# A change to a kernel

A Trainium2 kernel in Tile for eight cores. Each change is traced through the code before it is run; then its result is given, and at the end why.

## The inputs

From the reference program:

~~~python
kernel_name = 'mk_vit_tower_d1_tok_img1024_r4_d5178e'
~~~

The reference program's inputs, by name, type and shape, before any split over the cores:

~~~text
x: bfloat16 [4, 512, 256, 4]
L0_tok_weight: bfloat16 [256, 4]
L0_tok_weighted_sum: bfloat16 [256, 256]
L0_attn_qkv_w: bfloat16 [768, 256]
L0_attn_qkv_b: bfloat16 [768]
L0_attn_rpb: bfloat16 [16, 25]
L0_attn_proj_w: bfloat16 [256, 256]
L0_attn_proj_b: bfloat16 [256]
L0_ffn_controller: bfloat16 [256, 32, 4]
L0_ffn_f1: bfloat16 [256, 32, 4, 32]
L0_ffn_bias: bfloat16 [32, 4, 32]
L0_ffn_f2: bfloat16 [32, 4, 32, 256]
~~~

## The kernel

This version passes the check below.

~~~python
import numpy as np
import ml_dtypes
import concourse.bass as bass
from concourse import mybir
from concourse.libnrt import PhysicalAddress, get_dma_mask_from_physical, logical_to_physical_core_id
BF = mybir.dt.bfloat16
F32 = mybir.dt.float32
ACT = mybir.ActivationFunctionType
ALU = mybir.AluOpType
AX = mybir.AxisListType
NEG = -30000.0
def input_shard_spec():
    return {"x": (("core_a", "core_b"), None, None, None)}
def _f(ap, dims):
    return bass.AP(ap.tensor, ap.offset, [list(ap.ap[0])] + [list(d) for d in dims])
def _consts():
    bf = ml_dtypes.bfloat16
    p = np.arange(128)
    ident = np.eye(128, dtype=np.float32)
    flip = np.zeros((128, 128), np.float32)
    flip[p, (p // 32) * 32 + 31 - p % 32] = 1
    sumw = (p[:, None] // 32 == np.arange(64)[None, :] // 16).astype(np.float32)
    hm = ((p[:, None] // 16) % 4 == np.arange(128)[None, :] // 32).astype(np.float32)
    ca = np.concatenate([ident, flip, sumw, hm], axis=1).astype(bf)
    esel = np.zeros((128, 8, 128), np.float32)
    for s in range(8):
        for q in range(128):
            esel[16 * s + 4 * (q // 32) + q % 4, s, q] = 1
    gmask = ((p % 32) // 4)[:, None] == np.arange(256)[None, :] // 32
    tie = np.tile(np.linspace(0.0, 1e-6, 32).astype(np.float32), 8)
    hi = tie.astype(bf).astype(np.float32)
    tl = np.zeros((128, 128), np.float32)
    tr = np.zeros((128, 256), np.float32)
    tl[0:2] = 1
    tr[0] = hi
    tr[1] = tie - hi
    fbc = np.zeros((128, 128), np.float32)
    oneh = np.zeros((128, 32, 8, 4), np.float32)
    for t in range(32):
        oneh[t, t] = 1
    for e in range(4):
        fbc[32 + e] = np.where(p // 32 == e, 0.0, -1e30)
        oneh[32 + e, :, :, e] = 1
    cb = np.concatenate([esel.reshape(128, 1024), gmask, tl, tr, oneh.reshape(128, 1024)], axis=1).astype(bf)
    m = np.zeros((2, 128, 3, 44), np.float32)
    q = 31 - p % 32
    kk = np.arange(44)
    inter = (kk[None, :] >= q[:, None]) & (kk[None, :] <= q[:, None] + 12)
    k0 = kk - 6
    ni = np.maximum(q - 6, 0)
    start = (k0[None, :] >= ni[:, None]) & (k0[None, :] <= ni[:, None] + 12)
    k1 = 480 - 6 + kk
    ni = np.minimum(480 + q - 6, 512 - 13)
    end = (k1[None, :] >= ni[:, None]) & (k1[None, :] <= ni[:, None] + 12)
    for half in range(2):
        vs = [inter if half else start, inter, end if half else inter]
        for v in range(3):
            m[half, :, v] = np.where(vs[v], 0.0, NEG)
    return ca, cb, m.reshape(256, 132).astype(bf), fbc.astype(bf)
def kernel(tc, ins, outs):
    nc = tc.nc
    ins = {k: v[:] for k, v in ins.items()}
    out = outs[0][:]
    ca_np, cb_np, msk_np, fbc_np = _consts()
    ca_d = nc.inline_tensor(ca_np, name="ca_d")
    cb_d = nc.inline_tensor(cb_np, name="cb_d")
    msk_d = nc.inline_tensor(msk_np, name="msk_d")
    fbc_d = nc.inline_tensor(fbc_np, name="fbc_d")
    zero_d = nc.inline_tensor(np.zeros((1, 150), ml_dtypes.bfloat16), name="zero_d")
    pad_d = nc.dram_tensor("rpbpad", (1, 550), BF)
    with (
        tc.sbuf_pool(name="sb", bufs=1) as sb,
        tc.psum_pool(name="ph", bufs=1) as php,
        tc.psum_pool(name="ps", bufs=6) as psw,
    ):
        def T(shape, name, dt=BF, **k):
            return sb.tile(shape, dt, name=name, **k)
        def ps(shape, dt=F32):
            return psw.tile(shape, dt, name="w", tag="w")
        x2 = ins["x"].rearrange("b h i d -> (b h) (i d)")
        xo = [T([128, 1024], f"xo{t}") for t in range(2)]
        xh = T([32, 1024], "xh")
        ws = T([128, 2, 256], "ws")
        w4 = T([128, 2, 4], "w4")
        ca = T([128, 448], "ca")
        cb = T([128, 2688], "cb")
        msk = T([128, 132], "msk")
        qkvw = T([128, 6, 256], "qkvw")
        qkvb = T([128, 768], "qkvb")
        pjw = T([128, 2, 256], "pjw")
        pjb = T([128, 256], "pjb")
        ctl = T([128, 2, 128], "ctl")
        f1 = [T([128, 4096], f"f1_{t}") for t in range(2)]
        f2 = [T([128, 16, 256], f"f2_{t}") for t in range(2)]
        fbx = T([128, 128], "fbx")
        bias0 = T([128, 4, 44], "bias0")
        ones = T([128, 288], "ones")
        junk = T([128, 512], "junk")
        eps = T([128, 1], "eps", F32)
        ve = [T([128, 5, 4, 4, 16], f"ve{t}") for t in range(2)]
        pz = [[T([128, 8, 64], f"pz{t}{r}") for r in range(2)] for t in range(2)]
        every = [T([128, 7, 256], f"every{t}") for t in range(2)]
        def warm(n, cols=512, wk=None):
            wk = wk or ps([128, 512])
            for _ in range(n):
                nc.tensor.matmul(wk[:, 0:cols], lhsT=junk[:, 0:128], rhs=junk[:, 0:cols], start=True, stop=True)
        with tc.manual_schedule(engines={mybir.EngineType.PE, mybir.EngineType.Activation, mybir.EngineType.DVE, mybir.EngineType.Pool, mybir.EngineType.SP}):
            nc.vector.memset(junk[:], 0.0)
            nc.scalar.preload_act_table_set("natural_log_exp_and_others")
            nc.sync.dma_start(out=ca[:], in_=ca_d[:, :])
            nc.scalar.dma_start(out=w4[:], in_=ins["L0_tok_weight"].rearrange("(t p) d -> p t d", p=128))
            nc.scalar.dma_start(out=ws[:], in_=ins["L0_tok_weighted_sum"].rearrange("(t p) i -> p t i", p=128))
            nc.gpsimd.dma_start(out=pad_d[:, 75:475], in_=ins["L0_attn_rpb"].rearrange("h k -> (h k)").rearrange("(o k) -> o k", o=1))
            nc.gpsimd.dma_start(out=_f(pad_d[:, 0:1], [[475, 2], [1, 75]]), in_=_f(zero_d[:, 0:1], [[75, 2], [1, 75]]))
            pid = nc.sync.partition_id()
            half = nc.sync.snap(pid % 2)
            for t in range(2):
                nc.sync.dma_start(out=xo[t][:], in_=x2[bass.ds(half * 256 + t * 128, 128), :])
            nc.scalar.dma_start(out=xh[:], in_=x2[240:272, :])
            nc.sync.dma_start(out=qkvw[:], in_=ins["L0_attn_qkv_w"].rearrange("(t p) c -> p t c", p=128))
            nc.sync.dma_start(out=msk[:], in_=msk_d[bass.ds(half * 128, 128), :])
            for hp in range(4):
                nc.sync.dma_start(out=bias0[32 * hp:32 * hp + 32, :, :],
                                  in_=bass.AP(pad_d[:, :].tensor, hp * 25 + 50, [[1, 32], [100, 4], [1, 44]]))
            nc.sync.dma_start(out=pjw[:], in_=ins["L0_attn_proj_w"].rearrange("(t p) c -> p t c", p=128))
            nc.sync.dma_start(out=ctl[:], in_=ins["L0_ffn_controller"].rearrange("(t p) e s -> p t (e s)", p=128))
            nc.sync.dma_start(out=cb[:], in_=cb_d[:, :])
            nc.sync.dma_start(out=fbx[32:128, :], in_=fbc_d[32:128, :])
            nc.sync.dma_start(out=fbx[0:32, :], in_=ins["L0_ffn_bias"].rearrange("e s f -> (e s f)").rearrange("(t q) -> t q", q=128))
            f1d = ins["L0_ffn_f1"].rearrange("(t p) e s f -> p t (e s f)", p=128)
            f2d = ins["L0_ffn_f2"].rearrange("e s f d -> (e s f) d").rearrange("(t p) d -> p t d", p=128)
            for t in range(2):
                nc.sync.dma_start(out=f1[t][:], in_=f1d[:, t, :])
            for t in range(2):
                nc.sync.dma_start(out=f2[t][:], in_=f2d[:, 16 * t:16 * t + 16, :])
            warm(7)
            nc.vector.memset(eps[:], 1e-5)
            nc.vector.memset(ones[:], 0.0)
            nc.vector.memset(qkvb[:], 0.0)
            nc.vector.memset(pjb[:], 0.0)
            nc.vector.memset(ones[0:1, :], 1.0)
            nc.gpsimd.dma_start(out=qkvb[0:1, :], in_=ins["L0_attn_qkv_b"].rearrange("(o c) -> o c", o=1))
            nc.gpsimd.dma_start(out=pjb[0:1, :], in_=ins["L0_attn_proj_b"].rearrange("(o c) -> o c", o=1))
            for t in range(2):
                for r in range(2):
                    nc.gpsimd.memset(pz[t][r][:], 0.0)
            for t in range(2):
                nc.gpsimd.memset(ve[t][:], 0.0)
            bt = T([128, 2, 3, 2, 44], "bt")
            for r in range(2):
                for hf in range(2):
                    nc.gpsimd.tensor_tensor(out=bt[:, r, :, hf, :], in0=_f(bias0[:, 2 * hf + r, :], [[0, 3], [1, 44]]),
                                            in1=msk[:].rearrange("p (v k) -> p v k", v=3), op=ALU.add)
            ident = ca[:, 0:128]
            flip = ca[:, 128:256]
            sumw = ca[:, 256:320]
            esel = cb[:, 0:1024]
            gmask = cb[:, 1024:1280]
            tl = cb[:, 1280:1408]
            tr = cb[:, 1408:1664]
            oneh = cb[:, 1664:2688]
            def act(o, i, func=ACT.Copy, **k):
                nc.scalar.activation(out=o, in_=i, func=func, **k)
            def acopy(o, i):
                nc.scalar.copy(out=o, in_=i)
            def vcopy(o, i):
                nc.vector.tensor_copy(out=o, in_=i)
            h = [php.tile([128, 512], F32, name=f"h{t}") for t in range(2)]
            ht = [h[t][:, 0:256] for t in range(2)]
            w4f = T([128, 2, 4], "w4f", F32)
            wt = [T([128, 4, 256], f"wt{ih}") for ih in range(2)]
            xt = [T([128, 8, 128], f"xt{t}") for t in range(2)]
            xth = T([128, 8, 32], "xth")
            hn = [T([128, 256], f"hn{t}") for t in range(2)]
            hnh = T([32, 256], "hnh")
            qkvt = T([128, 2, 768], "qkvt")
            pjt = T([128, 2, 256], "pjt")
            hnt = T([128, 2, 256], "hnt")
            hnth = T([128, 2, 64], "hnth")
            kt = T([128, 2, 288], "kt")
            qe = [T([128, 2, 4, 4, 32], f"qe{t}") for t in range(2)]
            xn = [T([128, 256], f"xn{t}") for t in range(2)]
            xnt = [T([128, 2, 128], f"xnt{t}") for t in range(2)]
            pmT = T([128, 256], "pmT")
            pm = [T([128, 128], f"pm{t}") for t in range(2)]
            dt_ = T([128, 2, 8, 2, 64], "dt_")
            pe = [T([128, 8, 128], f"pe{t}") for t in range(2)]
            fo = [T([128, 256], f"fo{t}") for t in range(2)]
            it = [T([128, 8, 32], f"it{k}") for k in range(4)]
            inter = [T([128, 2, 256], f"inter{k}") for k in range(4)]
            def mm(o, l, r, start, stop, **k):
                nc.tensor.matmul(o, lhsT=l, rhs=r, start=start, stop=stop, skip_group_check=True, **k)
            def vmul(o, i, sc):
                nc.vector.tensor_scalar(out=o, in0=i, scalar1=sc, scalar2=None, op0=ALU.mult)
            def vrelu(o, i):
                nc.vector.tensor_scalar(out=o, in0=i, scalar1=0.0, scalar2=None, op0=ALU.max)
            def ln_stats(src, np_):
                st = sb.tile([np_, 6], F32, name="st", bufs=4)
                nc.vector.bn_stats(out=st[:], in_=src)
                return st
            def ln_aggr(st, np_):
                mvv = sb.tile([np_, 2], F32, name="mvv", bufs=4)
                nc.vector.bn_aggr(out=mvv[:], in_=st[:])
                return mvv
            def ln_rstd(mvv, np_):
                rs = sb.tile([np_, 2], F32, name="rs", bufs=4)
                act(rs[:, 0:1], mvv[:, 1:2], ACT.Ln, bias=eps[0:np_, :])
                act(rs[:, 1:2], rs[:, 0:1], ACT.Exp, scale=-0.5)
                return rs
            def ln_norm(dst, src, mvv, rs):
                nc.vector.tensor_scalar(out=dst, in0=src, scalar1=mvv[:, 0:1], scalar2=rs[:, 1:2], op0=ALU.subtract, op1=ALU.mult)
            def proj_bias(t):
                mm(ht[t], ones[:, 0:128], pjb[:], False, False)
            def chunk(src, c):
                ih, d = divmod(c, 4)
                return _f(src[:, 512 * ih + d:512 * ih + d + 1], [[4, 128]])
            def tok(dst, xt_):
                for c in range(8):
                    mm(dst, xt_[:, c, :], wt[c // 4][:, c % 4, :], c == 0, c == 7)
            def xtrans(t, cg):
                pt = ps([128, 4, 128], BF)
                for c in range(4):
                    nc.tensor.transpose(out=pt[:, c, :], in_=chunk(xo[t][:], 4 * cg + c), identity=ident)
                (acopy if t and not cg else vcopy)(xt[t][:, 4 * cg:4 * cg + 4, :], pt[:])
            vcopy(w4f[:], w4[:])
            dgs = [T([128, 4, 128], f"dg{oh}") for oh in range(2)]
            for oh in range(2):
                for d in range(4):
                    vmul(dgs[oh][:, d, :], ident, w4f[:, oh, d:d + 1])
            def wprod(oh, ih):
                pw = ps([128, 4, 128])
                mm(pw[:].rearrange("p a b -> p (a b)"), ws[:, oh, 128 * ih:128 * ih + 128], dgs[oh][:].rearrange("p a b -> p (a b)"), True, True)
                (vcopy if (oh, ih) == (0, 1) else acopy)(wt[ih][:, :, 128 * oh:128 * oh + 128], pw[:])
            for oh in range(2):
                for ih in range(2):
                    wprod(oh, ih)
            def hn_t(t):
                pt = ps([128, 2, 128], BF)
                for ch in range(2):
                    nc.tensor.transpose(out=pt[:, ch, :], in_=hn[t][:, 128 * ch:128 * ch + 128], identity=ident)
                (vcopy if t else acopy)(hnt[:, :, 128 * t:128 * t + 128], pt[:])
            qss = [T([128, 2, 128], f"qs{t}") for t in range(2)]
            def qproj(t):
                pq = ps([128, 2, 128])
                for hf in range(2):
                    for ch in range(2):
                        mm(pq[:, hf, :], qkvt[:, ch, 128 * hf:128 * hf + 128], hnt[:, ch, 128 * t:128 * t + 128], ch == 0, False)
                    mm(pq[:, hf, :], qkvb[:, 128 * hf:128 * hf + 128], ones[:, 0:128], False, True)
                return pq
            def qmask(t):
                nc.vector.tensor_tensor(out=qe[t][:].rearrange("p f b h q -> p (f b) h q"), in0=_f(qss[t][:, 0, 0:1], [[32, 8], [0, 4], [1, 32]]),
                                        in1=_f(ca[:, 320:321], [[0, 8], [32, 4], [1, 32]]), op=ALU.mult)
            xtrans(0, 0)
            xtrans(0, 1)
            pt = ps([128, 8, 32], BF)
            for c in range(8):
                nc.tensor.transpose(out=pt[:, c, :], in_=chunk(xh[:], c), identity=ident[0:32, 0:32])
            acopy(xth[:], pt[:])
            xtrans(1, 0)
            xtrans(1, 1)
            def qkvw_t(ch):
                pt = ps([128, 768], BF)
                for r in range(6):
                    nc.tensor.transpose(out=pt[:, 128 * r:128 * r + 128], in_=qkvw[:, r, 128 * ch:128 * ch + 128], identity=ident)
                return pt
            def score_bias(t):
                for r in range(2):
                    score_bias1(t, r)
            def score_bias1(t, r):
                ss = ps([128, 8, 44])[:]
                if True:
                    for n, (v, b0, nb) in enumerate([(0, 0, 1), (1, 1, 3)] if t == 0 else [(1, 0, 3), (2, 3, 1)]):
                        mm(ss[:, 2 * b0:2 * (b0 + nb), :], flip, _f(bt[:, r, v], [[0, nb], [44, 2], [1, 44]]), n == 0, False)
                    sm[t, r] = [ss, None]
            sm = {}
            tok(ht[0], xt[0])
            pq0 = qkvw_t(0)
            st0 = ln_stats(ht[0], 128)
            acopy(qkvt[:, 0, 0:256], pq0[:, 0:256])
            mv0 = ln_aggr(st0, 128)
            tok(ht[1], xt[1])
            rs0 = ln_rstd(mv0, 128)
            st1 = ln_stats(ht[1], 128)
            mv1 = ln_aggr(st1, 128)
            ln_norm(hn[0][:], ht[0], mv0, rs0)
            acopy(qkvt[:, 0, 256:768], pq0[:, 256:768])
            hh = ps([32, 256])
            tok(hh[:], xth)
            rs1 = ln_rstd(mv1, 128)
            ln_norm(hn[1][:], ht[1], mv1, rs1)
            sth = ln_stats(hh[:], 32)
            hn_t(0)
            pq1 = [ps([128, 256], BF), ps([128, 512], BF)]
            for r in range(6):
                nc.tensor.transpose(out=pq1[r >= 2][:, 128 * (r - 2 * (r >= 2)):128 * (r - 2 * (r >= 2)) + 128], in_=qkvw[:, r, 128:256], identity=ident)
            vcopy(qkvt[:, 1, 0:256], pq1[0][:])
            mvh = ln_aggr(sth, 32)
            acopy(qkvt[:, 1, 256:512], pq1[1][:, 0:256])
            score_bias1(0, 0)
            hn_t(1)
            score_bias1(0, 1)
            proj_bias(0)
            proj_bias(1)
            rsh = ln_rstd(mvh, 32)
            pq = qproj(0)
            act(qss[0][:], pq[:], scale=0.25)
            ln_norm(hnh[:], hh[:], mvh, rsh)
            nc.gpsimd.tensor_copy(out=_f(hnth[:, 0, 16:17], [[64, 2], [16, 2], [1, 16]]), in_=_f(hnt[:, 0, 0:1], [[256, 2], [240, 2], [1, 16]]))
            def kproj(dst, hf, src, start):
                for ch in range(2):
                    mm(dst, qkvt[:, ch, 256 + 128 * hf:384 + 128 * hf], src(ch), start and ch == 0, ch == 1)
            def vproj(t):
                vproj_out(t, vproj_mm(t))
            def vproj_mm(t):
                j0, nj = 5 * t, 5 - t
                pv = ps([128, 5, 64])
                for j in range(nj):
                    for ch in range(2):
                        for hp in range(4):
                            jj = j0 + j
                            src = hnth[:, ch, 4 * jj:4 * jj + 32] if jj in (0, 8) else hnt[:, ch, 32 * jj - 16:32 * jj + 16]
                            mm(pv[32 * hp:32 * hp + 32, j, :], src,
                               _f(qkvt[:, ch, 512 + 16 * hp:513 + 16 * hp], [[64, 4], [1, 16]]), ch == 0, False, tile_position=(0, 32 * hp))
                    for hp in range(4):
                        mm(pv[32 * hp:32 * hp + 32, j, :], ones[:, 0:32], _f(qkvb[:, 512 + 16 * hp:513 + 16 * hp], [[64, 4], [1, 16]]),
                           False, True, tile_position=(0, 32 * hp))
                return pv
            def vproj_out(t, pv):
                nj = 5 - t
                vs = T([128, 5, 64], "vs", bufs=2)
                acopy(vs[:, 0:nj, :], pv[:, 0:nj, :])
                for hp in range(4):
                    nc.gpsimd.tensor_copy(out=ve[t][32 * hp:32 * hp + 32, 0:nj, :, hp, :],
                                          in_=vs[32 * hp:32 * hp + 32, 0:nj, :].rearrange("p j (c d) -> p j c d", d=16))
                return vs
            def scores(t, bs):
                for b in bs:
                    for hf in range(2):
                        for r in range(2):
                            bg = 4 * t + b
                            mm(sm[t, r][0][:, 2 * b + hf, :], qe[t][64 * r:64 * r + 64, hf, b].rearrange("p a q -> p (a q)"),
                               kt[64 * r:64 * r + 64, hf, 32 * bg + 10:32 * bg + 54], False, b == bs[-1] and hf == 1)
            def rowmax(t, r):
                mx = T([128, 8], "mx", BF, bufs=4)
                nc.vector.tensor_reduce(out=mx[:], in_=sm[t, r][0], axis=AX.X, op=ALU.max, negate=True)
                sm[t, r][1] = mx
            def subm(t, r):
                s, mx = sm[t, r]
                mm(s.rearrange("p a b -> p (a b)"), ident, _f(mx[:], [[1, 8], [0, 44]]), False, True)
            def probs(t, r):
                act(pz[t][r][:, :, 10:54], sm[t, r][0], ACT.Exp)
                pTr = T([128, 8, 2, 32], "pT", bufs=4)
                nc.vector.transpose(out=pTr[:].rearrange("p a b q -> p (a b q)"), in_=pz[t][r][:].rearrange("p a b -> p (a b)"))
                pT[t, r] = pTr
            def sums(t):
                psm = [ps([128, 128]) for _ in range(2)]
                for r in range(2):
                    for hf in range(2):
                        for kb in range(2):
                            mm(psm[hf][64 * r:64 * r + 64].rearrange("p (b q) -> p b q", q=32), sumw, _f(pT[t, r][:, hf, kb, 0:1], [[128, 4], [1, 32]]), kb == 0, kb == 1)
                rl = T([128, 2, 128], "rl", F32, bufs=2)
                rc = T([128, 2, 128], "rc", F32, bufs=2)
                for hf in range(2):
                    act(rl[:, hf], psm[hf][:], ACT.Ln)
                for hf in range(2):
                    act(rc[:, hf], rl[:, hf], ACT.Exp, scale=-1.0)
                return rc
            def attend_mm(t, po, b):
                for hf in range(2):
                    for kb in range(2):
                        for r in range(2):
                            jj = 4 * t + b + kb
                            mm(po[64 * r:64 * r + 64, hf, 32 * b:32 * b + 32],
                               ve[jj // 5][:, jj % 5, 2 * hf + r].rearrange("p a d -> p (a d)"),
                               pT[t, r][:, 2 * b + hf, kb, :], kb == 0, kb == 1)
            def attend_out(t, po, rc):
                ot = T([128, 2, 128], "ot", bufs=2)
                for hf in range(2):
                    nc.vector.tensor_tensor(out=ot[:, hf], in0=po[:, hf], in1=rc[:, hf], op=ALU.mult)
                return ot
            def proj(t, ot):
                for hf in range(2):
                    mm(ht[t], ot[:, hf, :], pjt[:, hf, :], False, hf == 1)
            pqq = qproj(1)
            def kmain(hf):
                pk = h[hf][:, 256:512]
                kproj(pk, hf, lambda ch: hnt[:, ch, :], False)
                return pk
            pk0 = kmain(0)
            pt = ps([128, 2, 32], BF)
            for ch in range(2):
                nc.tensor.transpose(out=pt[:, ch, :], in_=hnh[:, 128 * ch:128 * ch + 128], identity=ident[0:32, 0:32])
            pk1 = kmain(1)
            qmask(0)
            act(qss[1][:], pqq[:], scale=0.25)
            acopy(kt[:, 0, 16:272], pk0)
            acopy(_f(hnth[:, 0, 0:1], [[64, 2], [48, 2], [1, 16]]), pt[:].rearrange("p c (s k) -> p c s k", k=16))
            acopy(kt[:, 1, 16:272], pk1)
            qmask(1)
            score_bias1(1, 0)
            pkh = ps([128, 2, 32])
            for hf in range(2):
                kproj(pkh[:, hf, :], hf, lambda ch: _f(hnth[:, ch, 0:1], [[48, 2], [1, 16]]), True)
            acopy(_f(kt[:, 0, 0:1], [[288, 2], [272, 2], [1, 16]]), pkh[:].rearrange("p c (s k) -> p c s k", k=16))
            score_bias1(1, 1)
            scores(0, (1, 2, 3))
            acopy(qkvt[:, 1, 512:768], pq1[1][:, 256:512])
            scores(0, (0,))
            scores(1, (0, 1, 2, 3))
            vproj(0)
            for t, r in ((0, 0), (0, 1), (1, 0), (1, 1)):
                rowmax(t, r)
            subm(0, 0)
            subm(0, 1)
            pv1 = vproj_mm(1)
            pT = {}
            probs(0, 0)
            probs(0, 1)
            vs1 = vproj_out(1, pv1)
            subm(1, 0)
            probs(1, 0)
            subm(1, 1)
            probs(1, 1)
            pt = ps([128, 2, 256], BF)
            for ch in range(2):
                for r in range(2):
                    nc.tensor.transpose(out=pt[:, ch, 128 * r:128 * r + 128], in_=pjw[:, r, 128 * ch:128 * ch + 128], identity=ident)
            acopy(pjt[:], pt[:])
            for t in range(2):
                nc.gpsimd.memset(every[t][:], 0.0)
            warm(1, 256)
            rc0 = sums(0)
            po0 = ps([128, 2, 128])
            for b in range(3):
                attend_mm(0, po0, b)
            attend_mm(0, po0, 3)
            ot0 = attend_out(0, po0, rc0)
            for hf in range(2):
                nc.vector.memset(h[hf][:, 256:512], 0.0)
            rc1 = sums(1)
            po1 = ps([128, 2, 128])
            for b in range(4):
                attend_mm(1, po1, b)
            proj(0, ot0)
            ot1 = attend_out(1, po1, rc1)
            st0 = ln_stats(ht[0], 128)
            mv0 = ln_aggr(st0, 128)
            bfull = [T([128, 256], f"bfull{k}") for k in range(2)]
            pb = [ps([128, 256]) for _ in range(2)]
            for k in range(2):
                mm(pb[k][:], fbx[:], oneh[:, 512 + 256 * k:768 + 256 * k], True, True)
                acopy(bfull[k][:], pb[k][:])
            rs0 = ln_rstd(mv0, 128)
            proj(1, ot1)
            warm(5, 256)
            st1 = ln_stats(ht[1], 128)
            mv1 = ln_aggr(st1, 128)
            rs1 = ln_rstd(mv1, 128)
            ln_norm(xn[0][:], ht[0], mv0, rs0)
            def xn_t(t):
                pt = [ps([128, 128], BF) for _ in range(2)]
                for ch in range(2):
                    nc.tensor.transpose(out=pt[ch][:], in_=xn[t][:, 128 * ch:128 * ch + 128], identity=ident)
                for ch in range(2):
                    (vcopy if t and ch else acopy)(xnt[t][:, ch, :], pt[ch][:])
            def route_tie():
                pl = ps([128, 4, 32])
                mm(pl[:].rearrange("p g t -> p (g t)"), tl, tr[:, 0:128], True, False)
                return pl
            def route_mm(t, pl):
                for ch in range(2):
                    mm(pl[:].rearrange("p g t -> p (g t)"), ctl[:, ch, :], xnt[t][:, ch, :], False, ch == 1)
            def route_out(t, pl):
                lm = T([128, 4], "lm", F32, bufs=2)
                nc.vector.tensor_reduce(out=lm[:], in_=pl[:], axis=AX.X, op=ALU.max)
                nc.vector.tensor_tensor(out=pmT[:, 128 * t:128 * t + 128].rearrange("p (g t) -> p g t", t=32), in0=pl[:], in1=_f(lm[:], [[1, 4], [0, 32]]), op=ALU.is_equal)
            def pm_t(t):
                nc.tensor.transpose(out=pmt[t][:], in_=pmT[:, 128 * t:128 * t + 128], identity=ident)
                acopy(pm[t][:], pmt[t][:])
            pds = {}
            def dispatch(t):
                for r in range(4):
                    low = t == 1 and r >= 2
                    pds[t, r] = pd = h[r - 2][:, 256:512].rearrange("p (d e) -> p d e", d=2) if low else W[4 * t + r][:, 0:256].rearrange("p (d e) -> p d e", d=2)
                    for d in range(2):
                        mm(pd[:, d, :], xn[t][32 * r:32 * r + 32, 128 * d:128 * d + 128], pm[t][32 * r:32 * r + 32, :], not low, True, tile_position=(32 * r, 0))
            def dt_out(t, r, eng, hs=(0, 1)):
                for_all = len(hs) == 2
                o = dt_[:, :, 4 * t + r] if for_all else dt_[:, hs[0], 4 * t + r]
                i = pds[t, r].rearrange("p d (h e) -> p h d e", h=2)
                eng(o, i if for_all else i[:, hs[0]])
            place = {(0, q): (q, 1) for q in range(4)} | {(1, 0): (4, 1), (1, 1): (5, 1), (1, 2): (0, 0), (1, 3): (1, 0)}
            def pps(t, q):
                b, u = place[t, q]
                return W[b][:, 256 * u:256 * u + 256].rearrange("p (j c) -> p j c", j=2)
            def expand(t, q, js=(0, 1)):
                for j in js:
                    s8 = 2 * q + j
                    mm(pps(t, q)[:, j, :], esel[:, 128 * s8:128 * s8 + 128], pmT[:, 128 * t:128 * t + 128], True, True)
            def expand_out(t, q):
                nc.vector.tensor_tensor(out=pe[t][:, 2 * q:2 * q + 2, :], in0=pps(t, q), in1=_f(gmask[:, 128 * t:128 * t + 1], [[0, 2], [1, 128]]), op=ALU.mult)
            xn_t(0)
            ln_norm(xn[1][:], ht[1], mv1, rs1)
            pl0 = route_tie()
            pl1 = route_tie()
            warm(2, 256)
            xn_t(1)
            route_mm(0, pl0)
            wk = ps([128, 512])
            warm(1, 256, wk)
            route_out(0, pl0)
            route_mm(1, pl1)
            warm(2, 256, wk)
            pmt = [ps([128, 128], BF) for _ in range(2)]
            W = [ps([128, 512]) for _ in range(6)]
            ipos = [W_[:, 0:256] for W_ in (W[4], W[5])] + [h[hf][:, 256:512] for hf in range(2)]
            def inner_bias(k):
                if k < 2:
                    mm(ipos[k], fbx[:], oneh[:, 256 * k:256 * k + 256], True, False)
                else:
                    acopy(ipos[k], bfull[k - 2][:])
            def inner(k):
                pi = ipos[k].rearrange("p (a b) -> p a b", b=32)
                for i in range(8):
                    ti = 8 * k + i
                    for d in range(2):
                        mm(pi[:, i, :], f1[d][:, 128 * ti:128 * ti + 128], _f(dt_[:, ti // 16, 0, d, 4 * (ti % 16):4 * (ti % 16) + 1], [[128, 8], [1, 4]]), False, i == 7 and d == 1)
                act(it[k][:], pi, ACT.Relu)
            opos = [(W[0], W[0]), (W[2], W[2]), (W[1], W[1]), (W[3], W[4])]
            def outer(k):
                for k2 in range(2):
                    u = k2 if k < 3 else 0
                    for c in range(4):
                        ti = 8 * k + 4 * k2 + c
                        mm(opos[k][k2][32 * c:32 * c + 32, 256 * u:256 * u + 256], it[k][:, 4 * k2 + c, :], f2[ti // 16][:, ti % 16, :], True, True, tile_position=(0, 32 * c))
            def combine(t, k):
                for s8 in (2 * k, 2 * k + 1):
                    mm(ht[t], pe[t][:, s8, :], inter[k][:, s8 % 2, :], False, s8 == 7)
            pm_t(0)
            route_out(1, pl1)
            for q in range(3):
                expand(0, q)
            expand(0, 3, (0,))
            pm_t(1)
            expand(0, 3, (1,))
            dispatch(0)
            dispatch(1)
            expand(1, 0)
            expand(1, 1)
            dt_out(0, 0, acopy)
            dt_out(0, 1, vcopy)
            dt_out(0, 2, acopy, (0,))
            dt_out(0, 3, vcopy, (0,))
            expand(1, 2)
            expand(1, 3)
            dt_out(1, 2, acopy, (0,))
            dt_out(1, 3, vcopy, (0,))
            dt_out(1, 0, acopy)
            dt_out(1, 1, vcopy, (0,))
            dt_out(0, 2, acopy, (1,))
            dt_out(1, 1, vcopy, (1,))
            dt_out(1, 2, acopy, (1,))
            dt_out(0, 3, vcopy, (1,))
            dt_out(1, 3, acopy, (1,))
            inner_bias(0)
            inner_bias(2)
            inner_bias(3)
            inner(0)
            inner_bias(1)
            inner(1)
            for t, q in ((0, 0), (1, 2), (0, 2), (0, 1), (1, 3), (0, 3), (1, 0)):
                expand_out(t, q)
            for k in range(2, 4):
                inner(k)
            for k in range(4):
                outer(k)
            for k in range(3):
                (vcopy if k == 1 else acopy)(inter[k][:].rearrange("p j c -> p (j c)"), opos[k][0][:])
            vcopy(inter[3][:, 0], W[3][:, 0:256])
            acopy(inter[3][:, 1], W[4][:, 0:256])
            expand_out(1, 1)
            for k in range(4):
                combine(0, k)
            acopy(fo[0][:], ht[0])
            for k in range(4):
                combine(1, k)
            vcopy(fo[1][:], ht[1])
        with tc.collective(replica_groups=[list(range(8))], shared_outs=[every[0][:], every[1][:]], sems=2) as cc:
            for arm in tc.SwitchCoreId([mybir.EngineType.Pool]):
                rank = arm.logical % 8
                if rank:
                    dst = PhysicalAddress.from_phys(
                        logical_to_physical_core_id(arm.logical - rank, arm.node_id_4), node_id=arm.node_id_4)
                    for t in range(2):
                        cc.remote_dma(every[t][:, rank - 1, :], fo[t][:], remote_sem=cc.sems[t], pid=dst.pnc, routing_id=dst.rid,
                                      dma_engine_mask=get_dma_mask_from_physical(arm.pa.phys, dst.phys))
                else:
                    base = arm.logical
                    cc.wait_entry_barrier(synchronizes=[every[0][:], every[1][:]])
                    for t in range(2):
                        n = 0
                        for r in range(1, 8):
                            src = logical_to_physical_core_id(base + r, arm.node_id_4)
                            n += bin(get_dma_mask_from_physical(src, arm.pa.phys)).count("1")
                        cc.wait_inc(cc.sems[t], n, acquire=[every[t][:]])
        of = out.rearrange("b h d -> (b h) d").rearrange("(r t p) d -> p t r d", p=128, t=2)
        with tc.manual_schedule(engines={mybir.EngineType.SP}):
            for t in range(2):
                nc.sync.dma_start(out=of[:, t, 0], in_=fo[t][:])
            nc.sync.dma_start(out=of[:, 0, 1:8], in_=every[0][:])
        nc.scalar.dma_start(out=of[:, 1, 1:8], in_=every[1][:])
~~~

## The check

Each version is built for the chip and then run in the instruction-level simulator with its race detector on. The run must end, and the outputs must be finite and agree with the reference within bounds. A version can fail by a data race, a semaphore race, a deadlock, NaN or inf, wrong values, a read of memory that it has not written, or a refusal by the build. The simulator fills memory that was never written with NaN and refuses most reads of bytes that still belong to an earlier tile. Tile gives a tile its slot at its first write; tiles of one tag take their slots in the order in which the code first writes them, while other ready work may be reordered; a deadlock over slots is found when the kernel is built.

## Change 1, to the kernel above

~~~diff
--- before.py
+++ after.py
@@ -56,16 +56,32 @@
         vs = [inter if half else start, inter, end if half else inter]
         for v in range(3):
             m[half, :, v] = np.where(vs[v], 0.0, NEG)
-    return ca, cb, m.reshape(256, 132).astype(bf), fbc.astype(bf)
+    m1 = np.zeros((2, 128, 2, 28), np.float32)
+    q = 15 - p % 16
+    kk = np.arange(28)
+    inter = (kk[None, :] >= q[:, None]) & (kk[None, :] <= q[:, None] + 12)
+    k1 = 496 - 6 + kk
+    ni = np.minimum(496 + q - 6, 512 - 13)
+    end = (k1[None, :] >= ni[:, None]) & (k1[None, :] <= ni[:, None] + 12)
+    for half in range(2):
+        for v, ok in enumerate([inter, end if half else inter]):
+            m1[half, :, v] = np.where(ok, 0.0, NEG)
+    msk = np.concatenate([m.reshape(256, 132), m1.reshape(256, 56)], axis=1).astype(bf)
+    flip1 = np.zeros((128, 128), np.float32)
+    flip1[p, (p // 16) * 16 + 15 - p % 16] = 1
+    hm1 = (p[:, None] // 16 == 4 * ((p[None, :] // 16) % 2) + p[None, :] // 32).astype(np.float32)
+    cc1 = np.concatenate([flip1, hm1], axis=1).astype(bf)
+    return ca, cb, msk, fbc.astype(bf), cc1
 def kernel(tc, ins, outs):
     nc = tc.nc
     ins = {k: v[:] for k, v in ins.items()}
     out = outs[0][:]
-    ca_np, cb_np, msk_np, fbc_np = _consts()
+    ca_np, cb_np, msk_np, fbc_np, cc_np = _consts()
     ca_d = nc.inline_tensor(ca_np, name="ca_d")
     cb_d = nc.inline_tensor(cb_np, name="cb_d")
     msk_d = nc.inline_tensor(msk_np, name="msk_d")
     fbc_d = nc.inline_tensor(fbc_np, name="fbc_d")
+    cc_d = nc.inline_tensor(cc_np, name="cc_d")
     zero_d = nc.inline_tensor(np.zeros((1, 150), ml_dtypes.bfloat16), name="zero_d")
     pad_d = nc.dram_tensor("rpbpad", (1, 550), BF)
     with (
@@ -84,7 +100,9 @@
         w4 = T([128, 2, 4], "w4")
         ca = T([128, 448], "ca")
         cb = T([128, 2688], "cb")
-        msk = T([128, 132], "msk")
+        msk = T([128, 188], "msk")
+        cc1 = T([128, 256], "cc1")
+        bias1 = T([128, 2, 28], "bias1")
         qkvw = T([128, 6, 256], "qkvw")
         qkvb = T([128, 768], "qkvb")
         pjw = T([128, 2, 256], "pjw")
@@ -97,8 +115,10 @@
         ones = T([128, 288], "ones")
         junk = T([128, 512], "junk")
         eps = T([128, 1], "eps", F32)
-        ve = [T([128, 5, 4, 4, 16], f"ve{t}") for t in range(2)]
-        pz = [[T([128, 8, 64], f"pz{t}{r}") for r in range(2)] for t in range(2)]
+        hnth = T([128, 2, 64], "hnth")
+        ve = [T([128, 5 + 3 * t, 4, 4, 16], f"ve{t}") for t in range(2)]
+        pz = [T([128, 8, 64], f"pz{r}") for r in range(2)]
+        pz1 = T([128, 16, 32], "pzb")
         every = [T([128, 7, 256], f"every{t}") for t in range(2)]
         def warm(n, cols=512, wk=None):
             wk = wk or ps([128, 512])
@@ -122,6 +142,11 @@
             for hp in range(4):
                 nc.sync.dma_start(out=bias0[32 * hp:32 * hp + 32, :, :],
                                   in_=bass.AP(pad_d[:, :].tensor, hp * 25 + 50, [[1, 32], [100, 4], [1, 44]]))
+            nc.sync.dma_start(out=cc1[:], in_=cc_d[:, :])
+            for hp in range(4):
+                for h2 in range(2):
+                    nc.sync.dma_start(out=bias1[32 * hp + 16 * h2:32 * hp + 16 * h2 + 16, :, :],
+                                      in_=bass.AP(pad_d[:, :].tensor, hp * 25 + h2 * 100 + 66, [[1, 16], [200, 2], [1, 28]]))
             nc.sync.dma_start(out=pjw[:], in_=ins["L0_attn_proj_w"].rearrange("(t p) c -> p t c", p=128))
             nc.sync.dma_start(out=ctl[:], in_=ins["L0_ffn_controller"].rearrange("(t p) e s -> p t (e s)", p=128))
             nc.sync.dma_start(out=cb[:], in_=cb_d[:, :])
@@ -141,16 +166,19 @@
             nc.vector.memset(ones[0:1, :], 1.0)
             nc.gpsimd.dma_start(out=qkvb[0:1, :], in_=ins["L0_attn_qkv_b"].rearrange("(o c) -> o c", o=1))
             nc.gpsimd.dma_start(out=pjb[0:1, :], in_=ins["L0_attn_proj_b"].rearrange("(o c) -> o c", o=1))
-            for t in range(2):
-                for r in range(2):
-                    nc.gpsimd.memset(pz[t][r][:], 0.0)
+            for z in (pz[0], pz[1], pz1, hnth):
+                nc.gpsimd.memset(z[:], 0.0)
             for t in range(2):
                 nc.gpsimd.memset(ve[t][:], 0.0)
             bt = T([128, 2, 3, 2, 44], "bt")
             for r in range(2):
                 for hf in range(2):
                     nc.gpsimd.tensor_tensor(out=bt[:, r, :, hf, :], in0=_f(bias0[:, 2 * hf + r, :], [[0, 3], [1, 44]]),
-                                            in1=msk[:].rearrange("p (v k) -> p v k", v=3), op=ALU.add)
+                                            in1=msk[:, 0:132].rearrange("p (v k) -> p v k", v=3), op=ALU.add)
+            bt1 = T([128, 2, 2, 28], "bt1")
+            for hf in range(2):
+                nc.gpsimd.tensor_tensor(out=bt1[:, :, hf, :], in0=_f(bias1[:, hf, :], [[0, 2], [1, 28]]),
+                                        in1=msk[:, 132:188].rearrange("p (v k) -> p v k", v=2), op=ALU.add)
             ident = ca[:, 0:128]
             flip = ca[:, 128:256]
             sumw = ca[:, 256:320]
@@ -176,9 +204,8 @@
             qkvt = T([128, 2, 768], "qkvt")
             pjt = T([128, 2, 256], "pjt")
             hnt = T([128, 2, 256], "hnt")
-            hnth = T([128, 2, 64], "hnth")
             kt = T([128, 2, 288], "kt")
-            qe = [T([128, 2, 4, 4, 32], f"qe{t}") for t in range(2)]
+            qe = [T([128, 2, 4, 4, 32], "qe0"), T([128, 2, 8, 8, 16], "qe1")]
             xn = [T([128, 256], f"xn{t}") for t in range(2)]
             xnt = [T([128, 2, 128], f"xnt{t}") for t in range(2)]
             pmT = T([128, 256], "pmT")
@@ -250,6 +277,9 @@
             def qmask(t):
                 nc.vector.tensor_tensor(out=qe[t][:].rearrange("p f b h q -> p (f b) h q"), in0=_f(qss[t][:, 0, 0:1], [[32, 8], [0, 4], [1, 32]]),
                                         in1=_f(ca[:, 320:321], [[0, 8], [32, 4], [1, 32]]), op=ALU.mult)
+            def qmask1(eng, n0, n1):
+                eng.tensor_tensor(out=qe[1][:].rearrange("p f b h q -> p (f b) h q")[:, n0:n1], in0=_f(qss[1][:].rearrange("p f q -> p (f q)")[:, 16 * n0:16 * n0 + 1], [[16, n1 - n0], [0, 8], [1, 16]]),
+                                  in1=_f(cc1[:, 128:129], [[0, n1 - n0], [16, 8], [1, 16]]), op=ALU.mult)
             xtrans(0, 0)
             xtrans(0, 1)
             pt = ps([128, 8, 32], BF)
@@ -263,9 +293,11 @@
                 for r in range(6):
                     nc.tensor.transpose(out=pt[:, 128 * r:128 * r + 128], in_=qkvw[:, r, 128 * ch:128 * ch + 128], identity=ident)
                 return pt
-            def score_bias(t):
-                for r in range(2):
-                    score_bias1(t, r)
+            def score_bias16():
+                ss = ps([128, 16, 28])
+                for n, (v, b0, nb) in enumerate([(0, 0, 7), (1, 7, 1)]):
+                    mm(ss[:, 2 * b0:2 * (b0 + nb), :], cc1[:, 0:128], _f(bt1[:, v, 0, 0:1], [[0, nb], [28, 2], [1, 28]]), n == 0, False)
+                sm[1] = [ss[:], None]
             def score_bias1(t, r):
                 ss = ps([128, 8, 44])[:]
                 if True:
@@ -298,6 +330,7 @@
             acopy(qkvt[:, 1, 256:512], pq1[1][:, 0:256])
             score_bias1(0, 0)
             hn_t(1)
+            vcopy(qkvt[:, 1, 512:768], pq1[1][:, 256:512])
             score_bias1(0, 1)
             proj_bias(0)
             proj_bias(1)
@@ -305,34 +338,29 @@
             pq = qproj(0)
             act(qss[0][:], pq[:], scale=0.25)
             ln_norm(hnh[:], hh[:], mvh, rsh)
-            nc.gpsimd.tensor_copy(out=_f(hnth[:, 0, 16:17], [[64, 2], [16, 2], [1, 16]]), in_=_f(hnt[:, 0, 0:1], [[256, 2], [240, 2], [1, 16]]))
+            nc.gpsimd.tensor_copy(out=hnth[:, :, 32:56], in_=hnt[:, :, 232:256])
+            nc.gpsimd.tensor_copy(out=hnth[:, :, 16:32], in_=hnt[:, :, 0:16])
             def kproj(dst, hf, src, start):
                 for ch in range(2):
                     mm(dst, qkvt[:, ch, 256 + 128 * hf:384 + 128 * hf], src(ch), start and ch == 0, ch == 1)
-            def vproj(t):
-                vproj_out(t, vproj_mm(t))
-            def vproj_mm(t):
-                j0, nj = 5 * t, 5 - t
-                pv = ps([128, 5, 64])
-                for j in range(nj):
+            def vproj_mm(t, js, pv):
+                for j in js:
+                    if t == 0:
+                        src = [hnth[:, ch, 0:32] if j == 0 else hnt[:, ch, 32 * j - 16:32 * j + 16] for ch in range(2)]
+                    else:
+                        src = [hnth[:, ch, 32:64] if j == 7 else hnt[:, ch, 120 + 16 * j:152 + 16 * j] for ch in range(2)]
                     for ch in range(2):
                         for hp in range(4):
-                            jj = j0 + j
-                            src = hnth[:, ch, 4 * jj:4 * jj + 32] if jj in (0, 8) else hnt[:, ch, 32 * jj - 16:32 * jj + 16]
-                            mm(pv[32 * hp:32 * hp + 32, j, :], src,
+                            mm(pv[32 * hp:32 * hp + 32, j, :], src[ch],
                                _f(qkvt[:, ch, 512 + 16 * hp:513 + 16 * hp], [[64, 4], [1, 16]]), ch == 0, False, tile_position=(0, 32 * hp))
                     for hp in range(4):
                         mm(pv[32 * hp:32 * hp + 32, j, :], ones[:, 0:32], _f(qkvb[:, 512 + 16 * hp:513 + 16 * hp], [[64, 4], [1, 16]]),
                            False, True, tile_position=(0, 32 * hp))
-                return pv
-            def vproj_out(t, pv):
-                nj = 5 - t
-                vs = T([128, 5, 64], "vs", bufs=2)
-                acopy(vs[:, 0:nj, :], pv[:, 0:nj, :])
-                for hp in range(4):
-                    nc.gpsimd.tensor_copy(out=ve[t][32 * hp:32 * hp + 32, 0:nj, :, hp, :],
-                                          in_=vs[32 * hp:32 * hp + 32, 0:nj, :].rearrange("p j (c d) -> p j c d", d=16))
-                return vs
+            vs = [T([128, 5 + 3 * t, 64], f"vs{t}") for t in range(2)]
+            def vexp(t, hp, eng):
+                eng(ve[t][32 * hp:32 * hp + 32, :, :, hp, :], vs[t][32 * hp:32 * hp + 32].rearrange("p j (c d) -> p j c d", d=16))
+            def gcopy(o, i):
+                nc.gpsimd.tensor_copy(out=o, in_=i)
             def scores(t, bs):
                 for b in bs:
                     for hf in range(2):
@@ -348,16 +376,19 @@
                 s, mx = sm[t, r]
                 mm(s.rearrange("p a b -> p (a b)"), ident, _f(mx[:], [[1, 8], [0, 44]]), False, True)
             def probs(t, r):
-                act(pz[t][r][:, :, 10:54], sm[t, r][0], ACT.Exp)
+                act(pz[r][:, :, 10:54], sm[t, r][0], ACT.Exp)
                 pTr = T([128, 8, 2, 32], "pT", bufs=4)
-                nc.vector.transpose(out=pTr[:].rearrange("p a b q -> p (a b q)"), in_=pz[t][r][:].rearrange("p a b -> p (a b)"))
+                nc.vector.transpose(out=pTr[:].rearrange("p a b q -> p (a b q)"), in_=pz[r][:].rearrange("p a b -> p (a b)"))
                 pT[t, r] = pTr
             def sums(t):
                 psm = [ps([128, 128]) for _ in range(2)]
                 for r in range(2):
                     for hf in range(2):
-                        for kb in range(2):
-                            mm(psm[hf][64 * r:64 * r + 64].rearrange("p (b q) -> p b q", q=32), sumw, _f(pT[t, r][:, hf, kb, 0:1], [[128, 4], [1, 32]]), kb == 0, kb == 1)
+                        if t == 0:
+                            for kb in range(2):
+                                mm(psm[hf][64 * r:64 * r + 64].rearrange("p (b q) -> p b q", q=32), sumw, _f(pT[t, r][:, hf, kb, 0:1], [[128, 4], [1, 32]]), kb == 0, kb == 1)
+                        else:
+                            mm(psm[hf][64 * r:64 * r + 64].rearrange("p (b q) -> p b q", q=16), sumw, _f(pT[1][:, 0, hf, r, 0:1], [[64, 8], [1, 16]]), True, True)
                 rl = T([128, 2, 128], "rl", F32, bufs=2)
                 rc = T([128, 2, 128], "rc", F32, bufs=2)
                 for hf in range(2):
@@ -365,14 +396,38 @@
                 for hf in range(2):
                     act(rc[:, hf], rl[:, hf], ACT.Exp, scale=-1.0)
                 return rc
-            def attend_mm(t, po, b):
+            def attend_mm(po, b):
                 for hf in range(2):
                     for kb in range(2):
                         for r in range(2):
-                            jj = 4 * t + b + kb
                             mm(po[64 * r:64 * r + 64, hf, 32 * b:32 * b + 32],
-                               ve[jj // 5][:, jj % 5, 2 * hf + r].rearrange("p a d -> p (a d)"),
-                               pT[t, r][:, 2 * b + hf, kb, :], kb == 0, kb == 1)
+                               ve[0][:, b + kb, 2 * hf + r].rearrange("p a d -> p (a d)"),
+                               pT[0, r][:, 2 * b + hf, kb, :], kb == 0, kb == 1)
+            def scores16():
+                for b in range(8):
+                    for hf in range(2):
+                        bg = 8 + b
+                        mm(sm[1][0][:, 2 * b + hf, :], qe[1][:, hf, b].rearrange("p a q -> p (a q)"),
+                           kt[:, hf, 16 * bg + 10:16 * bg + 38], False, b == 7 and hf == 1)
+            def rowmax16():
+                mx = T([128, 16], "mx1", BF)
+                nc.vector.tensor_reduce(out=mx[:], in_=sm[1][0], axis=AX.X, op=ALU.max, negate=True)
+                sm[1][1] = mx
+            def subm16():
+                s, mx = sm[1]
+                mm(s.rearrange("p a b -> p (a b)"), ident, _f(mx[:], [[1, 16], [0, 28]]), False, True)
+            def probs16():
+                act(pz1[:, :, 2:30], sm[1][0], ACT.Exp)
+                pTr = T([128, 8, 2, 2, 16], "pT1")
+                nc.vector.transpose(out=pTr[:].rearrange("p b f a q -> p (b f a q)"), in_=pz1[:].rearrange("p a b -> p (a b)"))
+                pT[1] = pTr
+            def attend16(po):
+                for b in range(8):
+                    for hf in range(2):
+                        for r in range(2):
+                            mm(po[64 * r:64 * r + 64, hf, 16 * b:16 * b + 16],
+                               ve[1][:, b, 2 * hf + r].rearrange("p a d -> p (a d)"),
+                               pT[1][:, b, hf, r, :], True, True)
             def attend_out(t, po, rc):
                 ot = T([128, 2, 128], "ot", bufs=2)
                 for hf in range(2):
@@ -394,53 +449,62 @@
             qmask(0)
             act(qss[1][:], pqq[:], scale=0.25)
             acopy(kt[:, 0, 16:272], pk0)
-            acopy(_f(hnth[:, 0, 0:1], [[64, 2], [48, 2], [1, 16]]), pt[:].rearrange("p c (s k) -> p c s k", k=16))
+            acopy(_f(hnth[:, 0, 8:9], [[64, 2], [48, 2], [1, 8]]), _f(pt[:, 0, 8:9], [[32, 2], [8, 2], [1, 8]]))
             acopy(kt[:, 1, 16:272], pk1)
-            qmask(1)
-            score_bias1(1, 0)
-            pkh = ps([128, 2, 32])
+            qmask1(nc.vector, 0, 12)
+            qmask1(nc.gpsimd, 12, 16)
+            score_bias16()
+            pkh = ps([128, 2, 16])
             for hf in range(2):
-                kproj(pkh[:, hf, :], hf, lambda ch: _f(hnth[:, ch, 0:1], [[48, 2], [1, 16]]), True)
-            acopy(_f(kt[:, 0, 0:1], [[288, 2], [272, 2], [1, 16]]), pkh[:].rearrange("p c (s k) -> p c s k", k=16))
-            score_bias1(1, 1)
+                kproj(pkh[:, hf, :], hf, lambda ch: _f(hnth[:, ch, 8:9], [[48, 2], [1, 8]]), True)
+            acopy(_f(kt[:, 0, 8:9], [[288, 2], [264, 2], [1, 8]]), pkh[:].rearrange("p c (s k) -> p c s k", k=8))
             scores(0, (1, 2, 3))
-            acopy(qkvt[:, 1, 512:768], pq1[1][:, 256:512])
             scores(0, (0,))
-            scores(1, (0, 1, 2, 3))
-            vproj(0)
-            for t, r in ((0, 0), (0, 1), (1, 0), (1, 1)):
-                rowmax(t, r)
+            pv0 = ps([128, 5, 64])
+            vproj_mm(0, (1, 2, 3), pv0)
+            scores16()
+            vproj_mm(0, (4, 0), pv0)
+            acopy(vs[0][:], pv0[:])
+            rowmax(0, 0)
+            rowmax(0, 1)
+            rowmax16()
+            vexp(0, 0, gcopy)
+            vexp(0, 1, gcopy)
+            vexp(0, 2, vcopy)
+            vexp(0, 3, vcopy)
             subm(0, 0)
             subm(0, 1)
-            pv1 = vproj_mm(1)
+            pv1 = ps([128, 8, 64])
+            vproj_mm(1, range(4), pv1)
+            subm16()
+            vproj_mm(1, range(4, 8), pv1)
             pT = {}
             probs(0, 0)
             probs(0, 1)
-            vs1 = vproj_out(1, pv1)
-            subm(1, 0)
-            probs(1, 0)
-            subm(1, 1)
-            probs(1, 1)
+            probs16()
+            acopy(vs[1][:], pv1[:])
+            vexp(1, 0, gcopy)
+            vexp(1, 1, acopy)
+            vexp(1, 2, vcopy)
+            vexp(1, 3, vcopy)
             pt = ps([128, 2, 256], BF)
             for ch in range(2):
                 for r in range(2):
                     nc.tensor.transpose(out=pt[:, ch, 128 * r:128 * r + 128], in_=pjw[:, r, 128 * ch:128 * ch + 128], identity=ident)
-            acopy(pjt[:], pt[:])
             for t in range(2):
                 nc.gpsimd.memset(every[t][:], 0.0)
             warm(1, 256)
             rc0 = sums(0)
             po0 = ps([128, 2, 128])
-            for b in range(3):
-                attend_mm(0, po0, b)
-            attend_mm(0, po0, 3)
+            for b in range(4):
+                attend_mm(po0, b)
+            acopy(pjt[:], pt[:])
             ot0 = attend_out(0, po0, rc0)
             for hf in range(2):
                 nc.vector.memset(h[hf][:, 256:512], 0.0)
             rc1 = sums(1)
             po1 = ps([128, 2, 128])
-            for b in range(4):
-                attend_mm(1, po1, b)
+            attend16(po1)
             proj(0, ot0)
             ot1 = attend_out(1, po1, rc1)
             st0 = ln_stats(ht[0], 128)
~~~

### Trace

1. Hunks, in order.
- `_consts`: `msk` grows to 188 columns; new `cc1` = flip1 (16-row flip) and hm1.
- Tiles: `msk` [128,188], `cc1` [128,256], `bias1` [128,2,28]; `hnth` moves earlier; `ve[1]` has 8 blocks; `pz` is now two tiles shared by r, plus `pz1` [128,16,32].
- DMAs: `cc1`, eight `bias1` loads from `pad_d`.
- Memsets: `pz`, `pz1`, `hnth`. New `bt1`.
- `qe[1]` is [128,2,8,8,16]; `qmask1` split over Vector and GpSimd.
- `score_bias16`: PSUM tile [128,16,28], tag `w`.
- `qkvt[:,1,512:768]` copy moves earlier, to Vector.
- `hnth` is filled by two GpSimd copies and one scalar copy; `vproj_mm`, `vexp`, `scores16`, `rowmax16`, `subm16`, `probs16`, `sums`, `attend16` are new or rewritten.
- Main sequence: order of PSUM `w` tiles changes; `pjt` copy moves later.

2. Geometry of the 16-query form. t=1 holds tokens 128..255 of the core's half: 8 blocks of 16 queries. Window of 28 keys: from first query −6 to last +6 is 16+12=28. `kt` column c holds local token c−16. Block bg=8+b starts at column 16*bg+10, token 16*bg−6. For b=0: column 138, token 122. For b=7: 250..277, tokens 234..261, so halo tokens 256..261 at columns 272..277 are needed.

3. Halo columns. `_f(kt[:, 0, 8:9], [[288,2],[264,2],[1,8]])` writes columns 8..15 and 272..279, disjoint from the main 16..271. Reads: t=0 block 0 starts at column 10; the end stops at 277. Covered. The source `_f(hnth[:, ch, 8:9], [[48,2],[1,8]])` gives hnth columns 8..15 and 56..63, 16 values, matching `pkh[:, hf, :]`.

4. hnth contents. Which halo tokens arrive? `xh` = x rows 240..272: on half 0 the last 16 (256..271) are the right halo, on half 1 the first 16 (240..255) are the left halo. `_f(pt[:, 0, 8:9], [[32,2],[8,2],[1,8]])` reads pt columns 8..15 (rows 248..255) and 16..23 (rows 256..263). They go to hnth 8..15 and 56..63 (8+48). So hnth 8..15 = local −8..−1, and 56..63 = local 256..263. `hnt[:, :, 232:256]` to 32..55, local 232..255; `hnt 0:16` to 16..31. hnth 32..63 is thus local 232..263; 0..7 are zeros from the memset. The memset, the copies and the scalar write are tracked by Tile. `pt` [128,2,32] has per-channel step 32: right.

5. V for t=1. Block j: `hnt[:, ch, 120 + 16*j : 152 + 16*j]`, tokens 120..151 for j=0 and 216..247 for j=6; j=7 uses hnth 32:64, tokens 232..263. The key window starts at token 122+16j−... for b=0, position 2 of the 32 rows. `pz1[:, :, 2:30]` places 28 probabilities at rows 2..29: token 122 at row 2. Agreed. Rows 0,1,30,31 stay zero from the memset.
V for t=0: j=0 uses hnth 0:32, local −16..15, first 8 zero. Its probability columns 10..53 mean tokens from −6; zeros at −16..−9 meet zero probability. j=4: hnt 112..143. As before.

6. Partition meaning of scores. qe[1] operand `qe[1][:, hf, b]` is [128, 8*16]: output partition = a*16+q with a from the 8 heads in hf. hm1: row p//16 equals `4*((c//16)%2) + c//32`. So column block a=c//16 selects head row 4*(a%2)+a//2. Hence partition 32*hp+16*h2+q holds head-row 4*h2+hp. bias1: partitions 32*hp+16*h2 read offset `hp*25 + h2*100 + 66` with step 200 per hf: head = hp+4*h2+8*hf. Query channel within hf: head 8*hf+row, row = 4*h2+hp. Agreed.
Does the old form agree? bias0 step 100 for index 2*hf+r: head hp+4*(2hf+r). Same numbering.

7. Flip and offset. Before flipping, row i reads pad at hp*25+h2*100+66+i+kk. Score needs rpb index key−query+12 with key offset kk−6: kk−6−q+12 = kk+6−q. Pad base 75: address 75+25*head+kk+6−q = 81−q+kk. With q=15−i: 66+i+kk. Matches. The old: 50+i, q=31−i: 81−q=50+i. Same. Maximum 75+100+200+66+15+27=483 below 550. Negative indices are masked by NEG. flip1 rows map p to (p//16)*16+15−p%16. Symmetric, so the transpose is harmless.

8. Masks. inter: kk from q to q+12, q=15−p%16 (unflipped). Token = kk−6, query q: |diff|≤6. End block: last 16 tokens, query 496+q, keys 490+kk; ni=min(490+q,499). Half 0 uses inter for v=1. Block 7 alone uses v=1: `[(0,0,7),(1,7,1)]`. But near the end, do queries in 480..495 need clamping? 480+15−6=489≤499, no. Queries 506.. in the last block use ni=499, kk=9, in window. But RPB for clamped queries: index key−query+12 = as low as 499−511+12=0, fits 25 entries. Right.

9. score_bias16: is `start` correct with two matmuls in one bank? 16*28*4=1792 bytes, one bank. The first has `n == 0` and clears the bank's bits; the second lands with bits clear and overwrites. The Trainium skill (PSUM) supports this. Operand `_f(bt1[:, v, 0, 0:1], [[0,nb],[28,2],[1,28]])`: bt1 layout [v,hf,k], so v offset 56, hf 28: right; 7*2*28=392 columns. Output slots 2*b+hf. Good.
`bt1[:, :, hf, :]` written from bias1[:,hf] broadcast over v, plus mask (v,28). Right. SBUF operands all on GpSimd.

10. qmask1. `qe[1]` rearranged "(f b) h q", n = f*8+b, 16 values, [n0:n1]. Input `qss[1]` flat [128,256], start 16*n0, dims [16,n],[0,8],[1,16]: f*128+b*16, right. For n0=12: index 192 start. `_f` uses the sliced AP's offset: fine. hm1 read [[0,n],[16,8],[1,16]] from cc1 column 128. Is hm1 the right width? 128 columns, indexes 0..127. The rearrange before the slice: f,b adjacent merges (8*128=1024). Fine. Four-dim AP (p + 3) fits. Both tensors start at partition 0. Vector and GpSimd write disjoint parts of qe[1]; scores16 reads both after them.

11. scores16: contraction over all 128 rows of kt half: qe masks other heads. Output column slots `2*b+hf`, 28 wide; k columns 28. All accumulate with start False onto bias: right. The old form used 64-row halves; here heads 8 in 128 rows of 16. kt channel order: qkvt columns 256+128*hf+row*16. Good.
sm[1] as a key beside (0,r): `sm[1][0]`. `rowmax16` result [128,16] with `negate`; into BF as `mx` was. subm16: `_f(mx[:], [[1,16],[0,28]])`, 448 columns ≤512. stop True.

12. probs16: pz1 [128,512]; Vector transpose works on 32×32 blocks, as the skill's Vector page says. Block index = 2*b+hf: slot of 32 key positions. Output block: partition 32*hp+k, column 32*slot+row, row = 16*h2+q. pT1 [128,8,2,2,16] = (b, hf, h2, q): right. `pT[1][:, b, hf, r, :]` picks r=h2, head 4*r+hp+8*hf.

13. attend16: lhsT `ve[1][:, b, 2*hf+r]` [128, 4*16], partition 32*hp+key. ve[t] written `ve[t][32hp.., :, :, hp, :]` from vs "(c d)", c = index of 64-step: qkvt column `512+16*hp` + 64*c, head hp+4c, c=2hf+r. Off-diagonal zeros from memset. Output po[64r.., hf, 16b..]: partitions 64r+16hp+d = head 4r+hp of hf. Right, matches proj channel order. First-write flags: True,True per disjoint column with quadrants 64r: each clears the bank's bits, data retained, single matmul each. Nothing accumulates.
attend_mm in t=0 alternates r within kb: (kb=0,r=0),(kb=0,r=1),(kb=1,r=0),(kb=1,r=1): r in different quadrants, so no clear between; the hf/b groups close first. Safe.

14. sums(1): `_f(pT[1][:, 0, hf, r, 0:1], [[64,8],[1,16]])`: b step = 2*2*16=64. Right. Output 64 partitions, sumw[k] row p//32 to column//16: partitions 64r+16hp+d. Output view (b q) q=16: 128 columns. pT[1] is a tile.

15. vproj_mm accumulation: pv1 [128,8,64] = 512 fp32, one bank. Start at ch==0 for each (j,hp), on quadrant hp; ch=1 follows with start False before the next j's ch=0; j's groups close before the next start in that quadrant. Column tiles different. But subm16 between writes another tile. Fine. The source width for hnt j=6: 216..248 ≤256. pv0 split (1,2,3),(4,0): each j closed. All five written before `acopy(vs[0][:], pv0[:])`.

16. pz sharing: probs(0,0) uses pz[0], probs(0,1) pz[1], t=1 uses pz1. No reuse. `pz[t][r]` remaining references: none printed.
vexp engines: `gcopy`, `vcopy`, `acopy`, SBUF to SBUF, same partition on both sides; 32*hp starts legal. `acopy` for hp=1 partitions 32..63. GpSimd memset of ve first; Tile tracks overlaps.

17. PSUM slots: 6 of tag `w`, h0 and h1 two banks: 8 in all. Could the order deadlock under in-order engine streams (`manual_schedule`)? List w allocations by first write from pq0. pq0 A; hh B; pq1[0] C, pq1[1] D; sm00 E; hn_t(0) pt precedes pq1; hn_t(1) pt; sm01; pq; pqq; pt; sm1; pkh; pv0; pv1; pjw pt; sums...
Live long: pq1[1] was held until late in the old code; now it is released early by `vcopy(qkvt[:, 1, 512:768], ...)` after hn_t(1). At sm1: live sm00, sm01, sm1 plus pkh, then pv0, pv1: six at most, versus old four sm, so fewer. At pjw pt (needs a sixth after pv0): live sm00, sm01, sm1, pv1, pt = 5, pv0 freed by `acopy(vs[0])`. warm: needs a slot; sm00 freed by probs. Then psm ×2, po0. Now pjt copy is after attend_mm: pt live through warm 1, psm 2, po0 =5, with pv1 freed by acopy(vs[1]) earlier in ACT order. sums' ACT Ln precede the pjt copy; they need only PE. rc1's psm ×2 next: pt freed by acopy before. No circular wait: ACT order probs, vs1, vexp, Ln, pjt copy; in this stretch PE waits for slots on earlier ACT work. qproj(0) stage: live sm00, sm01, pq, pqq, hh until ln_norm(hnh), pt: six at most, and pq1[1] freed by the early Vector copy. That copy sits on Vector before ln_norm(hnh), waiting on PE transposes already issued. hn_t(1)'s copy is also Vector: earlier. No cycle.

18. Vector order at the moved copy: `vcopy` reads pq1[1] columns 256:512 while ACT's `acopy` reads 0:256 of the same bank; a read against a read collides on silicon. Tile's same-bank serialization covers two engines within one tensor. Closed.

19. kproj halves: `kmain(0)` accumulates into `h[0][:,256:512]` with start False: unchanged. pkh [128,2,16] hf=0 starts, stops, then hf=1 starts: disjoint columns, closed. `acopy` output 2×2×8 from "p c (s k)" k=8: 16=2*8. Right.

20. Unwritten reads: qkvt[:,1,512:768] now precedes vproj. `cc1` DMA precedes use. `bias1` covers partitions 32hp+16h2, 128 in all, [16,2,28]. `pad_d` written by GpSimd DMAs beforehand, tracked as for bias0. msk DMA `msk_d[bass.ds(half*128,128),:]`, 188 columns, concatenated rows 256: yes, m1.reshape(256,56). `hnth` name was moved above its memset. Space grows: pz drops 2 KiB, pz1 adds 1 KiB, ve[1] +768 B, qe[1] +2 KiB, cc1 512 B, vs about 0; small against the passing code.

21. `_f(hnth[:, 0, 8:9], ...)` steps stay in row 128 elements: 64+48+8+7=127. pt view 8+32+8+7=55 <64. `vs` tiles are [128,5,64],[128,8,64] with vexp reading all blocks, all written. Shadowing: `vs` in `_consts` is local. `vproj_mm` with `range(4)` is iterable. `qmask(1)` no longer called, so its [32,8] view never meets qe[1].

22. Weighing. Numbers, masks, head order, slots and first writes all agree. The riskiest new access is the t=1 halo: `hnth[:, ch, 32:64]` mixing a copy and a scalar write; it is closed by `[[64, 2], [48, 2], [1, 8]]` landing on 56..63. Residual risk lies in slot order and in the exact dependence tracking. The forecast is a pass.

Verdict before the run: it passes the check (chance of passing: 83 in 100).

### Result

The version passed the check.

## Why change 1 passed

A near version deadlocked:

~~~text
concourse.bass_interp.DeadlockException: Deadlock detected!
Tile pz1_132 (needed by I-190, InstMemset from kernel.py::170) is waiting for a slot of tag 'pz1' (without tag= or offset=, a tile's tag is its name) of pool 'sb' (bufs=1); all of that tag's slots are held by pz1_131.
If the tiles on a line above must be live at the same time, raise bufs= for their tag or give some of them another tag.
Core 0, ins I-191, InstMemset from kernel.py::170 deadlocked waiting for instruction I-190, InstMemset from kernel.py::170 to start in instruction I-191
[cut]
~~~

From that version to this one:

~~~diff
--- before.py
+++ after.py
@@ -119,5 +119,5 @@
         ve = [T([128, 5 + 3 * t, 4, 4, 16], f"ve{t}") for t in range(2)]
         pz = [T([128, 8, 64], f"pz{r}") for r in range(2)]
-        pz1 = T([128, 16, 32], "pz1")
+        pz1 = T([128, 16, 32], "pzb")
         every = [T([128, 7, 256], f"every{t}") for t in range(2)]
         def warm(n, cols=512, wk=None):
~~~

The kernel's helper `T` passes `name=`, and no call gives it a `tag=` or `offset=`, so a tile's tag is its name, as the message says, and pool `sb` has `bufs=1`. `pz = [T([128, 8, 64], f"pz{r}") for r in range(2)]` already uses the names `pz0` and `pz1`. The Python variable `pz1` is a third tile, and `pz1 = T([128, 16, 32], "pzb")` gives it a tag of its own. The variable's name plays no part.

In the near version that string was `"pz1"`. Then `for z in (pz[0], pz[1], pz1, hnth)` first writes `pz[1]`, which takes the only slot, and next memsets the new tile. The message shows this: `pz1_132`, needed by I-190, waits while `pz1_131` holds the slot. I-191, a memset from the same line (likely `hnth`), waits for I-190 to start.

The slot comes free only after the last use of `pz[1]`, the transpose in `probs(0, 1)`. Its scores need `bt`, whose `nc.gpsimd.tensor_tensor` adds stand behind the memsets on the same in-order Pool stream, so the wait cannot end. Tile finds it while building, and no program results. The rule that decides is the tag rule, from the message. With `"pzb"` all three tiles are live together without sharing a slot.

The trace in hindsight. The forecast was right. No step decided the point that the near version exposes: step 16 says "No reuse" of the `pz` tiles by their uses and never compares the name strings, and step 17 counts only tag `w`. Step 20 is false in "ve[1] +768 B": 5 to 8 blocks of 256 two-byte elements is 2560 to 4096 bytes, so +1536. Its "vs about 0" is also wrong: two slots of 640 bytes become 640 and 1024, so +384, and it leaves out the 1 KiB of `pT1`. The geometry, masks and head order of steps 2 to 15 agree with the code on recount. The pass settles the doubts of step 22 on slot order and dependences for the simulator; it settles nothing about the chip.

To carry over. When a change adds a tile to a `bufs=1` pool whose tags default to names, compare its name string with every name that an f-string in the same pool generates, not with the Python variables.
